# A change to a kernel

A Trainium2 kernel in raw Bass. Each change is traced through the code before it is run; then its result is given, and at the end why.

## The inputs

From the reference program:

~~~python
kernel_name = 'mk_gps_d4_gnn_r32_71f0c4'
~~~

The reference program's inputs, by name, type and shape:

~~~text
x: float32 [625, 512]
src: int32 [10000]
dst: int32 [10000]
edge_attr_8: float32 [10000, 8]
L0_gnn_Wl0: float32 [512, 512]
L0_gnn_bl0: float32 [512]
L0_gnn_Wr0: float32 [512, 512]
L0_gnn_g0: float32 [512]
L0_gnn_b0: float32 [512]
L0_gnn_Wl1: float32 [512, 512]
L0_gnn_bl1: float32 [512]
L0_gnn_Wr1: float32 [512, 512]
L0_gnn_g1: float32 [512]
L0_gnn_b1: float32 [512]
L0_gnn_Wl2: float32 [512, 512]
L0_gnn_bl2: float32 [512]
L0_gnn_Wr2: float32 [512, 512]
L0_gnn_g2: float32 [512]
L0_gnn_b2: float32 [512]
L0_gnn_a_prelu: float32 [1]
L0_mix_w_qkv: float32 [1536, 512]
L0_mix_w_out: float32 [512, 512]
L0_mix_b_out: float32 [512]
L0_ffn_Wr0: float32 [512, 4]
L0_ffn_W1_0: float32 [4, 512, 64]
L0_ffn_b1_0: float32 [4, 64]
L0_ffn_W2_0: float32 [4, 64, 512]
L0_ffn_b2_0: float32 [4, 512]
L0_ffn_Wr1: float32 [512, 8]
L0_ffn_W1_1: float32 [8, 512, 64]
L0_ffn_b1_1: float32 [8, 64]
L0_ffn_W2_1: float32 [8, 64, 512]
L0_ffn_b2_1: float32 [8, 512]
L1_gnn_W_self1: float32 [512, 512]
L1_gnn_W_neigh1: float32 [512, 512]
L1_gnn_b1: float32 [512]
L1_gnn_W_self2: float32 [512, 512]
L1_gnn_W_neigh2: float32 [512, 512]
L1_gnn_b2: float32 [512]
L1_mix_W_in: float32 [512, 512]
L1_mix_b_in: float32 [512]
L1_mix_Wq: float32 [64, 32]
L1_mix_Wk: float32 [64, 32]
L1_mix_Wv: float32 [64, 64]
L1_mix_W_out: float32 [512, 512]
L1_mix_b_out: float32 [512]
L1_ffn_W_f: float32 [1024, 512]
L1_ffn_b_f: float32 [512]
L1_ffn_W_i: float32 [1024, 512]
L1_ffn_b_i: float32 [512]
L1_ffn_W_c: float32 [1024, 512]
L1_ffn_b_c: float32 [512]
L1_ffn_W_o: float32 [1024, 512]
L1_ffn_b_o: float32 [512]
L2_gnn_Wq: float32 [512, 512]
L2_gnn_bq: float32 [512]
L2_gnn_Wk: float32 [512, 512]
L2_gnn_bk: float32 [512]
L2_gnn_Wv: float32 [512, 512]
L2_gnn_bv: float32 [512]
L2_gnn_Wo: float32 [512, 512]
L2_gnn_bo: float32 [512]
L2_mix_w_qkv: float32 [512, 1536]
L2_mix_w_proj: float32 [512, 512]
L2_mix_b_proj: float32 [512]
L2_ffn_gate_w: float32 [8, 512]
L2_ffn_w1: float32 [8, 512, 128]
L2_ffn_b1: float32 [8, 128]
L2_ffn_w2: float32 [8, 128, 512]
L2_ffn_b2: float32 [8, 512]
L2_ffn_sw1: float32 [512, 512]
L2_ffn_sb1: float32 [512]
L2_ffn_sw2: float32 [512, 512]
L2_ffn_sb2: float32 [512]
L3_gnn_W1: float32 [512, 256]
L3_gnn_b1: float32 [256]
L3_gnn_W2: float32 [256, 512]
L3_gnn_b2: float32 [512]
L3_gnn_Wg: float32 [512, 256]
L3_gnn_att_src: float32 [2, 128]
L3_gnn_att_dst: float32 [2, 128]
L3_gnn_bias_g: float32 [256]
L3_gnn_W3: float32 [256, 512]
L3_gnn_b3: float32 [512]
L3_mix_Wq: float32 [512, 512]
L3_mix_bq: float32 [512]
L3_mix_Wk: float32 [512, 512]
L3_mix_bk: float32 [512]
L3_mix_Wv: float32 [512, 512]
L3_mix_bv: float32 [512]
L3_mix_Wo: float32 [512, 512]
L3_mix_bo: float32 [512]
L3_mix_gamma: float32 [512]
L3_mix_beta: float32 [512]
L3_ffn_router_w: float32 [512, 8]
L3_ffn_router_b: float32 [8]
L3_ffn_Wi: float32 [8, 512, 2048]
L3_ffn_Wh: float32 [8, 512, 2048]
L3_ffn_b: float32 [8, 2048]
L3_ffn_Wo: float32 [8, 512, 512]
L3_ffn_bo: float32 [8, 512]
~~~

## The kernel

This version passes the check below. Parts that the changes do not touch are left out, as marked.

~~~python
from contextlib import ExitStack
import concourse.bass as bass
from concourse import mybir
F32 = mybir.dt.float32
BF16 = mybir.dt.bfloat16
F16 = mybir.dt.float16
I32 = mybir.dt.int32
U32 = mybir.dt.uint32
ALU = mybir.AluOpType
ACT = mybir.ActivationFunctionType
AX_X = mybir.AxisListType.X
LAST = 8
DONE = {1: "L0.done", 2: "F1.y", 3: "L1.done", 4: "L1f.hs", 5: "L2.done", 6: "L2f.eo1", 7: "L3.done", 8: "L3f.y7"}
N = 625
NT = 5
R = N // NT
D = 512
KC = D // 128
E = 10000
ET = 80
EP = E // ET
H = 8
BIG = 1.0e30
RING = 4
LS_FILL = 8
SLOTS = 4
ROWS = {
# ... lines 28 to 37 left out
ROW_HALVES = sorted(ROWS)
NROWS = max(len(x) for x in ROWS.values())
EBIAS = {2: ["L0_ffn_b2_0", "L0_ffn_b2_1"], 6: ["L2_ffn_b2"], 8: ["L3_ffn_bo"]}
COLS = [("L1_mix_b_in", 4), ("L1_ffn_b_f", 4), ("L1_ffn_b_i", 4), ("L1_ffn_b_o", 4), ("L1_ffn_b_c", 4),
# ... lines 42 to 47 left out
NCOLS = _n
WEIGHTS = [
# ... lines 50 to 81 left out
TILES = [
# ... lines 83 to 118 left out
MADE = [
# ... lines 120 to 143 left out
def kind_of(name):
    return name.split(".")[1].rstrip("0123456789")
def network(nc, io, last):
# ... lines 147 to 156 left out
    for name, k, half in MADE:
# ... lines 158 to 164 left out
    with ExitStack() as ctx:
        def sb(name, shape, dt=F32):
            return ctx.enter_context(nc.sbuf_tensor(name, shape, dt))
        def sem(name):
            return ctx.enter_context(nc.semaphore(name))
        PS = ctx.enter_context(nc.psum_tensor("PS", [128, SLOTS, 1024], F32))
        PSF = PS[:, :, :].rearrange("p s n -> p (s n)")
        ring = sb("ring", [128, RING, 2048])
        BUF = sb("BUF", [128, 10 * 2560])
        X = sb("X", [128, NT, D])
        AC = sb("AC", [128, NT, N])
        AH = sb("AH", [128, NT, N])
# ... lines 177 to 193 left out
        nw = sb("nw", [128, 4, NT])
        nwi = sb("nwi", [128, NT], I32)
        sm = sb("sm", [128, 12, NT, 8])
        smr = sb("smr", [128, 6, NT, 8])
        den = sb("den", [128, NT, 8])
        small = sb("small", [128, 64])
        ls_parts = sb("ls_parts", [128, KC, 32], BF16)
        ls_act = sb("ls_act", [128, 16])
        ls_gate = sb("ls_gate", [128, 20])
        ls_pr = sb("ls_pr", [128, 8])
        ls_2c = sb("ls_2c", [128, 4])
        ls_th = sb("ls_th", [128, 4])
        ls_rest = sb("ls_rest", [128, 4])
        ls_h2 = sb("ls_h2", [128, 4])
        def B(n, count=1):
            return BUF[:, n * 2560:(n + count) * 2560]
        def rowsof(ap, w=D):
            return ap[0:R, 0:NT * w].rearrange("p (t f) -> p t f", t=NT)
        def colsof(ap, k=KC):
            return ap[:, 0:k * N].rearrange("p (c n) -> p c n", c=k)
# ... lines 214 to 223 left out
        out_done = sem("out_done")
        dve_step = sem("dve_step")
        act_step = sem("act_step")
        pool_step = sem("pool_step")
        l1_hot = sem("l1_hot")
        l1_used = sem("l1_used")
        ls_full = sem("ls_full")
        ls_pre = sem("ls_pre")
        ls_sig = sem("ls_sig")
        ls_cell = sem("ls_cell")
        ls_tanh = sem("ls_tanh")
        ls_h = sem("ls_h")
        ls_part = sem("ls_part")
        rk_hot = sem("rk_hot")
        rk_seen = sem("rk_seen")
        rk_cum = sem("rk_cum")
        rk_pos = sem("rk_pos")
        rk_put = sem("rk_put")
        attr_in = sem("attr_in")
# ... lines 243 to 257 left out
        sorted_d = nc.dram_tensor("sorted_edges", (E + 1, 10), F32).ap()
        q_d = nc.dram_tensor("q_nodes", (N, D), F32).ap()
        k_d = nc.dram_tensor("k_nodes", (N, D), F32).ap()
        v_d = nc.dram_tensor("v_nodes", (N, D), F32).ap()
        block = ctx.enter_context(nc.Block())
        def full(stage, i):
            return tile_full, first[stage][0] + i + 1
        def evacd(stage, i=None):
            g0, k = first[stage]
            who, n = evac_at[g0 + (k - 1 if i is None else i)]
            return evac[who], n
        def made(name, n=None):
            kind = kind_of(name)
            k = [m[1] for m in MADE if m[0] == name][0]
            return made_sem[kind], made_at[name] + (k if n is None else n)
        def slot(stage, i):
            return PS[:, (first[stage][0] + i) % SLOTS, :]
        def bank(stage, i):
            return slot(stage, i)[:, 0:512]
        def half_done(half):
            return evacd(DONE[half]) if DONE[half] in first else made(DONE[half])
        def rows_ready(half):
            return rows_in, 16 * (ROW_HALVES.index(half) + 1)
        def ebias_ready(half):
            return ebias_in, 16 * (sorted(EBIAS).index(half) + 1)
        emitted = {}
        def make(ins, name):
            emitted[name] = emitted.get(name, 0) + 1
            ins.then_inc(made_sem[kind_of(name)], 1)
        def took(ins, stage, i):
            emitted[stage] = emitted.get(stage, 0) + 1
            assert emitted[stage] == i + 1
            ins.then_inc(evac[evac_at[first[stage][0] + i][0]], 1)
        def weight(name):
            n = weight_at[name]
            _, k, w, _ = weights[n]
            return ring[:, n % RING, 0:k * w].rearrange("p (k w) -> p k w", k=k)
        def weight_ready(name):
            n = weight_at[name]
            return weight_in[n % RING], 16 * (n // RING + 1)
        class Steps:
            def __init__(self, eng, s):
                self.eng, self.sem, self.n = eng, s, 0
            def done(self, ins):
                self.n += 1
                ins.then_inc(self.sem, 1)
                return self.n
            def after(self, n=None):
                self.eng.wait_ge(self.sem, self.n if n is None else n)
# ... lines 307 to 348 left out
        og = rowsof(B(5), 256)
        sd = sb("sd", [128, 4, NT])
        mxc = sb("mxc", [128, 2, NT])
        lx = AH[:, :, :].rearrange("p a b -> p (a b)")[:, 0:KC * N].rearrange("p (c n) -> p c n", c=KC)
        ls_out = colsof(B(0))
        ls_w = BUF[:, 2560:2560 + 12288].bitcast(BF16).rearrange("p (s j c n) -> p s j c n", s=3, j=4, c=KC)
        ls_turn = BUF[:, 2560 + 12288:2560 + 12800]
        ls_gx = BUF[:, 6 * 2560:6 * 2560 + 16 * N].rearrange("p (g n) -> p g n", g=16)
        ls_sum = PS[:, 0, 0:512]
        @block.sync
        def _(sp):
            with nc.allow_non_contiguous_dma("layouts"):
                sp.dma_start(src_i[0:EP, :, :], io["edges"]).then_inc(edges_in, 16)
                sp.dma_start(X[0:R, :, :], io["x"].rearrange("(t p) f -> p t f", p=R)).then_inc(x_in, 16)
                sp.dma_start(cols[:, :], io["cols"]).then_inc(consts_in, 16)
                sp.dma_start(wr[:, :, :, :], io["routers"]).then_inc(consts_in, 16)
                for n, (name, k, w, user) in enumerate(weights):
                    if n >= RING:
                        old = weights[n - RING][3]
                        if old.startswith("split"):
                            sp.wait_ge(*made("L1f.split", int(old[5:]) + 1))
                        else:
                            sp.wait_ge(*full(old, first[old][1] - 1))
                    sp.dma_start(ring[:, n % RING, 0:k * w].rearrange("p (k w) -> p k w", k=k),
                                 io[name]).then_inc(weight_in[n % RING], 16)
            sp.wait_ge(*half_done(last))
            sp.dma_start(io["out"].rearrange("(t p) f -> p t f", p=R), X[0:R, :, :]).then_inc(out_done, 16)
            sp.wait_ge(out_done, 16)
        @block.gpsimd
        def _(pool):
# ... lines 379 to 392 left out
            def mins(layer):
                tq, tk = colsof(tmpB), rowsof(tmpB)
                for c in range(KC):
                    pool.wait_ge(*evacd(layer + ".q", c))
                    make(nc.gpsimd.tensor_scalar(tq[:, c, :], qT[:, c, :], 0.0, None, ALU.min), layer + ".qmin")
                pool.wait_ge(*made(layer + ".qfm"))
                for t in range(NT):
                    pool.wait_ge(*evacd(layer + ".k", t))
                    make(nc.gpsimd.tensor_scalar(tk[:, t, :], kR[:, t, :], 0.0, None, ALU.min), layer + ".kmin")
            def load_rows(half):
                if half > 1:
                    pool.wait_ge(*half_done(half - 1))
                k = len(ROWS[half]) * D
                j = ROW_HALVES.index(half)
                pool.dma_start(rows[:, :, :].rearrange("p a b -> p (a b)")[:, 0:k],
                               io["rows"][j:j + 1, 0:k].to_broadcast([128, k])).then_inc(rows_in, 16)
                if half in EBIAS:
                    j = sorted(EBIAS).index(half)
                    pool.dma_start(eb[:, :, :], io["ebias"][j]).then_inc(ebias_in, 16)
# ... lines 412 to 428 left out
            if last >= 4:
# ... lines 430 to 435 left out
                st.done(nc.gpsimd.affine_select(out=tri, in_=tri, compare_op=ALU.is_gt, fill=0.0, base=0,
                                                pattern=[[1, EP]], channel_multiplier=-1))
                pool.wait_ge(*evacd("L1f.gx3"))
                pool.dma_start(attr[0:EP, :], io["attr"]).then_inc(attr_in, 16)
                st.after()
# ... lines 441 to 452 left out
                def scatter(it, u):
                    rk.tensor_copy(idx_stage[0:EP, u:u + 1], place[0:EP, bass.ds(it * 2 + u, 1)]).then_inc(staged, 1)
                    rk.tensor_copy(row_stage[0:EP, u, :], table[0:EP, bass.ds(it * 2 + u, 1), :]).then_inc(staged, 1)
                    pool.wait_ge(staged, it * 4 + (2 * u + 2))
                    pool.sem_inc(sent, 1)
                    pool.indirect_dma_start(sorted_d, bass.IndirectOffsetOnAxis(ap=idx_stage[0:EP, u:u + 1], axis=0),
                                            row_stage[0:EP, u, :], None).then_inc(scattered[u], 16)
# ... lines 460 to 465 left out
            if last >= 5:
# ... lines 467 to 480 left out
                def gather_qk(it, u):
                    for j in range(2):
                        rk.tensor_copy(idx_stage[0:EP, 2 * u + j:2 * u + j + 1],
                                       eidx[0:EP, j, bass.ds(it * 4 + u, 1)]).then_inc(qk_staged, 1)
                    pool.wait_ge(qk_staged, it * 8 + (2 * u + 2))
                    pool.sem_inc(sent, 1)
                    for j, (to, of) in enumerate(((gat_q, q_d), (gat_k, k_d))):
                        pool.indirect_dma_start(to[u], None, of, bass.IndirectOffsetOnAxis(
                            ap=idx_stage[0:EP, 2 * u + j:2 * u + j + 1], axis=0)).then_inc(qk_in[u], 16)
# ... lines 490 to 496 left out
                def gather_v(it, u):
                    rk.tensor_copy(idx_stage[0:EP, 2 * u:2 * u + 1],
                                   eidx[0:EP, 1, bass.ds(it * 2 + u, 1)]).then_inc(v_staged, 1)
                    pool.wait_ge(v_staged, it * 2 + (u + 1))
                    pool.sem_inc(sent, 1)
                    pool.indirect_dma_start(gat_v[u], None, v_d, bass.IndirectOffsetOnAxis(
                        ap=idx_stage[0:EP, 2 * u:2 * u + 1], axis=0)).then_inc(v_in[u], 16)
# ... lines 504 to 521 left out
        def _(pe):
            def begin(stage, i):
                g = first[stage][0] + i
                if g >= SLOTS:
                    who, n = evac_at[g - SLOTS]
                    pe.wait_ge(evac[who], n)
                return slot(stage, i)
            def mm_all(out, terms, stop_inc=True):
                for j, (a, b) in enumerate(terms):
                    ins = nc.tensor.matmul(out, a, b, start=(j == 0), stop=(j == len(terms) - 1))
                return ins
            def rows_stage(stage, terms, w=D):
                for t in range(NT):
                    o = begin(stage, t)
                    mm_all(o[0:R, 0:w], terms(t)).then_inc(tile_full, 1)
            def halves_stage(stage, c, terms, parts=128):
                o = begin(stage, c)
                for a, b in ((0, 512), (512, N)):
                    ins = mm_all(o[0:parts, a:b], terms(a, b))
                ins.then_inc(tile_full, 1)
            def dense_rows(stage, pairs, k=KC, w=D, extra=None):
                rows_stage(stage, lambda t: [(a[:, c, t * R:(t + 1) * R], b[:, c, 0:w]) for a, b in pairs
                                             for c in range(k)] + (extra(t) if extra else []), w)
            def dense_cols(stage, a, b, outs, k=KC):
                for o in range(outs):
                    halves_stage(stage, o, lambda lo, hi: [(b[:, c, 128 * o:128 * o + 128], a[:, c, lo:hi])
                                                           for c in range(k)])
            def turn_rows(stage, a, ready, k=KC):
                for t in range(NT):
                    o = begin(stage, t)
                    ready(t)
                    for c in range(k):
                        ins = nc.tensor.transpose(o[:, c * R:(c + 1) * R], a[:, t, 128 * c:128 * c + 128],
                                                  ident[0:R, 0:R])
                    ins.then_inc(tile_full, 1)
            def aggregate(stage, h):
                for c in range(KC):
                    halves_stage(stage, c, lambda lo, hi: [(h[:, t, 128 * c:128 * c + 128], AH[0:R, t, lo:hi])
                                                           for t in range(NT)])
# ... lines 561 to 589 left out
            def pieces():
                for s in range(NT):
                    a = 0
                    while a < N:
                        c = s * N + a
                        b = min(N, a + 512 - c % 512)
                        yield s, a, b, c
                        a = b
# ... lines 598 to 615 left out
            def conv(L, i, h, ht):
                aggregate(f"{L}.agg{i}", h)
                pe.wait_ge(*weight_ready(f"L0_gnn_Wl{i}"))
                pe.wait_ge(*weight_ready(f"L0_gnn_Wr{i}"))
                pe.wait_ge(*evacd(f"{L}.agg{i}"))
                dense_rows(f"{L}.conv{i}", [(agT, weight(f"L0_gnn_Wl{i}")), (ht, weight(f"L0_gnn_Wr{i}"))])
            def qkv(L):
                pe.wait_ge(*weight_ready(L + "_wq"))
                dense_cols(L + ".q", xnT, weight(L + "_wq"), KC)
                pe.wait_ge(*weight_ready(L + "_wk"))
                dense_rows(L + ".k", [(xnT, weight(L + "_wk"))])
                pe.wait_ge(*weight_ready(L + "_wv"))
                dense_rows(L + ".v", [(xnT, weight(L + "_wv"))])
            def att_out(L):
                turn_rows(L + ".oT", oR, lambda t: pe.wait_ge(*evacd(L + ".num", t)))
                pe.wait_ge(*evacd(L + ".oT"))
                pe.wait_ge(*weight_ready(L + "_wo"))
                dense_rows(L + ".out", [(oT, weight(L + "_wo"))])
# ... lines 634 to 645 left out
            def router(stage, a, which, n):
                o = begin(stage, 0)
                for t in range(NT):
                    ins = mm_all(o[0:R, n * t:n * t + n], [(a[:, c, t * R:(t + 1) * R], wr[:, which, c, 0:n])
                                                          for c in range(KC)])
                ins.then_inc(tile_full, 1)
            def turn_probs(stage, a, n):
                o = begin(stage, 0)
                for t in range(NT):
                    ins = nc.tensor.transpose(o[0:n, 128 * t:128 * t + R], a[0:R, t, 0:n], ident[0:R, 0:R])
                ins.then_inc(tile_full, 1)
# ... lines 657 to 746 left out
            if last >= 4:
                turn_rows("L1f.xnT", xn, lambda t: pe.wait_ge(*made("L1f.xn", t + 1)))
                o = begin("sort.deg", 0)
                pe.wait_ge(*made("sort.srcdeg"))
# ... lines 751 to 753 left out
                ins.then_inc(tile_full, 1)
                pe.wait_ge(*evacd("L1f.xnT"))
                for j, gname in enumerate("ifoc"):
                    pe.wait_ge(*weight_ready("L1_wx_" + gname))
                    dense_cols(f"L1f.gx{j}", lx, weight("L1_wx_" + gname), KC)
                pe.wait_ge(*evacd("L1f.gx3"))
                pe.wait_ge(*made("L1f.split"))
                pe.wait_ge(*made("sort.offs"))
                pe.wait_ge(*made("sort.consts"))
                pe.wait_ge(*evacd("sort.deg"))
                pe.sem_inc(rk_cum, 1)
                def step(t):
                    pe.wait_ge(ls_h, t * 3 + 3)
                    for c in range(KC):
                        for s in range(3):
                            for j in range(4):
                                ins = nc.tensor.matmul(ls_sum[32 * j:32 * j + 32, :], ls_parts[:, c, :],
                                                       ls_w[:, s, j, c, :], start=(c == 0 and s == 0),
                                                       stop=(c == KC - 1 and s == 2))
                    ins.then_inc(ls_full, 1)
                def fill(k):
                    for _ in range(k):
                        nc.tensor.matmul(PS[:, 3, 0:512], ls_w[:, 0, 0, 0, 0:128], ls_w[:, 0, 0, 0, :],
                                         start=True, stop=True)
                def rank(it, u):
                    pe.wait_ge(rk_hot, it * 2 + (u + 1))
                    pe.wait_ge(rk_seen, it * 2 + (u + 1))
                    pe.wait_ge(rk_pos, it * 2 + (u + 1))
                    for a, b in ((0, 512), (512, N)):
                        ins = mm_all(PS[0:EP, 1 + u, a:b], [(row0, offs_hi[:, a:b]), (row0, offs_lo[:, a:b]),
                                                            (oneb, seen[u][:, a:b]), (tri, hot_rank[u][:, a:b])])
                    ins.then_inc(rk_cum, 1)
                with pe.Fori(0, ET // 2) as it:
                    for u in range(2):
                        step(it * 2 + u)
                        rank(it, u)
                        fill(LS_FILL - 4)
                with pe.Fori(ET, N) as t:
                    step(t)
                    fill(LS_FILL)
                pe.wait_ge(ls_h, 3 * N + 3)
                for t in range(NT):
                    o = begin("L1f.hs", t)
                    for c in range(KC):
                        ins = nc.tensor.transpose(o[0:R, 128 * c:128 * c + 128], ls_out[:, c, t * R:(t + 1) * R],
                                                  ident[:, :])
                    ins.then_inc(tile_full, 1)
# ... lines 801 to 896 left out
                def spread(stage, j, column):
                    o = begin(stage, j)
                    for t in range(NT):
                        ins = nc.tensor.matmul(o[0:R, 128 * t:128 * t + R], column(t).to_broadcast([R, R]),
                                               ident[0:R, 0:R], start=True, stop=True)
                    ins.then_inc(tile_full, 1)
# ... lines 903 to 946 left out
        def _(act):
            st = Steps(act, act_step)
            def copy_rows(stage, dst, w=D, n=NT):
                for t in range(n):
                    act.wait_ge(*full(stage, t))
                    took(nc.scalar.activation(dst(t), bank(stage, t)[0:R, 0:w], ACT.Copy), stage, t)
            def copy_turned(stage, dst, k=KC):
                for t in range(NT):
                    act.wait_ge(*full(stage, t))
                    took(nc.scalar.activation(dst[:, :, t * R:(t + 1) * R],
                                              bank(stage, t)[:, 0:k * R].rearrange("p (c n) -> p c n", c=k),
                                              ACT.Copy), stage, t)
            def copy_cols(stage, dst, n, func=ACT.Copy, scale=1.0, bias=None):
                for c in range(n):
                    act.wait_ge(*full(stage, c))
                    kw = {"bias": bias(c)} if bias else {}
                    took(nc.scalar.activation(dst(c), slot(stage, c)[:, 0:N], func, scale=scale, **kw), stage, c)
            def exps(L):
                tq, tk = colsof(tmpB), rowsof(tmpB)
                for c in range(KC):
                    act.wait_ge(*made(L + ".qmin", c + 1))
                    make(nc.scalar.activation(tq[:, c, :], tq[:, c, :], ACT.Exp), L + ".qexp")
                for t in range(NT):
                    act.wait_ge(*made(L + ".kmin", t + 1))
                    make(nc.scalar.activation(tk[:, t, :], tk[:, t, :], ACT.Exp), L + ".kexp")
            hT, agT = colsof(B(3)), colsof(B(4))
# ... lines 973 to 983 left out
            def copy_probs(stage, n):
                act.wait_ge(*full(stage, 0))
                took(nc.scalar.activation(combT[0:n, :].rearrange("e (t p) -> e t p", t=NT),
                                          slot(stage, 0)[0:n, 0:640].rearrange("e (t p) -> e t p", t=NT)[:, :, 0:R],
                                          ACT.Copy), stage, 0)
            def exp_small(L, n):
                act.wait_ge(*made(L + ".sub"))
                make(nc.scalar.activation(sm[0:R, 1, :, 0:n], sm[0:R, 1, :, 0:n], ACT.Exp), L + ".pexp")
            if last >= 2:
# ... lines 993 to 1001 left out
            if last >= 3:
                copy_turned("L1.xnT", xnT)
                copy_cols("L1.agg0", lambda c: agT[:, c, :], KC)
                act.wait_ge(consts_in, 2 * 16)
                cb = COL_AT["L1_mix_b_in"]
                copy_cols("L1.xm", lambda c: colsof(B(6))[:, c, :], KC, ACT.Identity,
# ... lines 1008 to 1010 left out
                for t in range(NT):
                    act.wait_ge(*evacd("L1.mq", t))
                    make(nc.scalar.activation(mqR[:, t, :], mqR[:, t, :], ACT.Exp), "L1.pexp")
                copy_cols("L1.mk", lambda c: mkT[:, c, :], 2)
                copy_rows("L1.mv", lambda t: rowsof(B(9))[:, t, :])
                act.wait_ge(*made("L1.kneg"))
                for c in range(2):
                    make(nc.scalar.activation(mkT[:, c, :], mkT[:, c, :], ACT.Exp, bias=small[:, 12 + c:13 + c],
# ... lines 1019 to 1024 left out
                copy_turned("L1.oT", colsof(B(9)))
            if last >= 4:
                copy_turned("L1f.xnT", lx)
                act.wait_ge(*made("L1f.halfbias"))
                for j, gname in enumerate("ifoc"):
                    cb = COL_AT["L1_ffn_b_" + gname]
                    copy_cols(f"L1f.gx{j}", lambda c: ls_gx[:, 4 * j + c, :], KC, ACT.Identity,
                              scale=1.0 if gname == "c" else 0.5, bias=lambda c: cols[:, cb + c:cb + c + 1])
                with act.Fori(0, N) as t:
                    act.wait_ge(ls_pre, t + 1)
                    nc.scalar.activation(ls_gate[:, 0:16], ls_act[:, :], ACT.Tanh).then_inc(ls_sig, 1)
                    act.wait_ge(ls_cell, t * 2 + 2)
                    nc.scalar.activation(ls_th[:, :], ls_2c[:, :], ACT.Tanh, scale=0.5).then_inc(ls_tanh, 1)
            if last >= 5:
                copy_turned("L2.xnT", xnT)
                copy_cols("L2.q", lambda c: qT[:, c, :], KC)
                copy_rows("L2.k", lambda t: kR[:, t, :])
                copy_rows("L2.v", lambda t: vR[:, t, :])
                exps("L2")
                copy_turned("L2.oT", oT)
                act.wait_ge(*evacd("L2.out"))
                for j in range(20):
                    act.wait_ge(*full("L2.lT", j))
                    took(nc.scalar.activation(lrow.rearrange("h (p t) -> h t p", t=ET)[:, 4 * j:4 * j + 4, :],
                                              bank("L2.lT", j)[0:8, 0:500].rearrange("h (q p) -> h q p", q=4),
                                              ACT.Copy), "L2.lT", j)
                act.wait_ge(*evacd("L2.mR"))
                make(nc.scalar.activation(logit[0:EP, :, :], logit[0:EP, :, :], ACT.Exp), "L2.pexp")
                copy_turned("L2.yT", colsof(B(4)))
            def col(name, c):
                return cols[:, COL_AT[name] + c:COL_AT[name] + c + 1]
# ... lines 1056 to 1063 left out
            if last >= 7:
# ... lines 1065 to 1067 left out
                for t in range(NT):
                    act.wait_ge(*full("L3.xp", t))
                    took(nc.scalar.activation(xp[:, t, :, 0:128], bank("L3.xp", t)[0:R, 0:256].rearrange(
                        "p (h f) -> p h f", h=2), ACT.Copy), "L3.xp", t)
                def copy_spread(stage, n, dst):
                    for j in range(n):
                        act.wait_ge(*full(stage, j))
                        took(nc.scalar.activation(dst(j).rearrange("p (t n) -> p t n", t=NT),
                                                  slot(stage, j)[0:R, 0:640].rearrange("p (t n) -> p t n", t=NT)[:, :, 0:R],
                                                  ACT.Copy), stage, j)
                copy_spread("L3.sdB", 4, lambda j: sB[:, j, :])
                copy_spread("L3.mxB", 2, lambda j: mB[:, j, :])
                for j in range(10):
                    act.wait_ge(*made("L3.sub", j + 1))
                    make(nc.scalar.activation(pT[:, j, :], pT[:, j, :], ACT.Exp), "L3.pexp")
                copy_turned("L3.gT", colsof(B(3), 2), 2)
# ... lines 1084 to 1086 left out
            if last >= 8:
# ... lines 1088 to 1090 left out
                for e in range(8):
                    if e:
                        act.wait_ge(*made(f"L3f.hid{e - 1}"))
                    for b, x, at, func in ((2, "i", 0, ACT.Sigmoid), (3, "g", 8, ACT.Tanh), (4, "o", 12, ACT.Sigmoid)):
                        copy_cols(f"L3f.{x}{e}", lambda c: colsof(B(b))[:, c, :], KC, func,
                                  bias=lambda c: col("L3_ffn_b", 16 * e + at + c))
                    act.wait_ge(*made(f"L3f.cell{e}"))
                    make(nc.scalar.activation(colsof(B(2)), colsof(B(2)), ACT.Tanh), f"L3f.tc{e}")
        @block.vector
        def _(dve):
            st = Steps(dve, dve_step)
            V = nc.vector
            def row(name, w=D):
                for names in ROWS.values():
                    if name in names:
                        return rows[0:R, names.index(name), 0:w]
# ... lines 1107 to 1122 left out
            def normalize(src, put):
                for t in range(NT):
                    st.done(V.bn_stats(stats[0:R, t, :], src[:, t, :]))
                st.after()
                for t in range(NT):
                    st.done(V.bn_aggr(mv[0:R, t, :], stats[0:R, t, :]))
                st.after()
                st.done(V.tensor_scalar(nw[0:R, 0, :], mv[0:R, :, 1], 1e-5, None, ALU.add))
                st.after()
                y = rsqrt()
                for t in range(NT):
                    put(t, mv[0:R, t, 0:1], y[:, t:t + 1])
            Xr = X[0:R, :, :]
            def norm_x(stage, dst=None):
                d = xn if dst is None else dst
                normalize(Xr, lambda t, m, r: make(V.tensor_scalar(d[:, t, :], Xr[:, t, :], m, r, ALU.subtract, ALU.mult),
                                                   stage + ".xn"))
# ... lines 1140 to 1146 left out
            def one_hot(it, u):
                V.tensor_scalar(hot[0:EP, 2 * u * 1024:2 * u * 1024 + N], iota[0:EP, :],
                                ids[0:EP, 0, bass.ds(it * 2 + u, 1)], None, ALU.is_equal)
                V.tensor_scalar(hot[0:EP, (2 * u + 1) * 1024:(2 * u + 1) * 1024 + N], iota[0:EP, :],
                                ids[0:EP, 1, bass.ds(it * 2 + u, 1)], None, ALU.is_equal).then_inc(l1_hot, 1)
            for u in range(2):
                one_hot(0, u)
# ... lines 1154 to 1174 left out
            def feature_maps(L):
                tq, tk = colsof(tmpB), rowsof(tmpB)
                for c in range(KC):
                    dve.wait_ge(*made(L + ".qexp", c + 1))
                    make(V.scalar_tensor_tensor(qT[:, c, :], qT[:, c, :], 0.0, tq[:, c, :], ALU.max, ALU.add), L + ".qfm")
                for t in range(NT):
                    dve.wait_ge(*made(L + ".kexp", t + 1))
                    make(V.scalar_tensor_tensor(kR[:, t, :], kR[:, t, :], 0.0, tk[:, t, :], ALU.max, ALU.add), L + ".kfm")
# ... lines 1183 to 1194 left out
                def put(t, m, r):
                    st.done(V.tensor_scalar(u5[:, t, :], u5[:, t, :], m, r, ALU.subtract, ALU.mult))
# ... lines 1197 to 1265 left out
            def bc(ap, n):
                return ap.unsqueeze(2).to_broadcast([R, NT, n])
# ... lines 1268 to 1305 left out
            def over_sum(L, dst, src, n, tiny=0.0):
                st.done(V.reduce_sum(smr[0:R, 2, :, 0], src, AX_X))
                st.after()
                if tiny:
                    st.done(V.tensor_scalar(smr[0:R, 2, :, 0], smr[0:R, 2, :, 0], tiny, None, ALU.add))
                    st.after()
                st.done(V.reciprocal(smr[0:R, 3, :, 0], smr[0:R, 2, :, 0]))
                st.after()
                make(V.tensor_tensor(dst, src, bc(smr[0:R, 3, :, 0], n), ALU.mult), L + ".prob") if L else \
                    st.done(V.tensor_tensor(dst, src, bc(smr[0:R, 3, :, 0], n), ALU.mult))
            def level(lv, n):
                L = f"F{lv}"
# ... lines 1318 to 1391 left out
            if last >= 4:
# ... lines 1393 to 1410 left out
                                st.done(ins)
                        st.after()
                        if s < 2:
                            for q in range(4):
                                st.done(V.tensor_tensor(quarter[q], quarter[q], part[s][q], ALU.subtract))
                            st.after()
                V.memset(ls_gate[:, 16:20], 0.0).then_inc(ls_cell, 1)
                V.memset(ls_parts[:, :, :], 0.0).then_inc(ls_h, 3)
                dve.wait_ge(*full("sort.deg", 0))
                took(V.tensor_copy(cnt_src.rearrange("p (t n) -> p t n", t=NT),
                                   slot("sort.deg", 0)[0:R, 0:640].rearrange("p (t n) -> p t n", t=NT)[:, :, 0:R]), "sort.deg", 0)
                dve.wait_ge(*evacd("sort.deg"))
                st.done(V.memset(zeros, 0.0))
                st.after()
# ... lines 1425 to 1436 left out
                def rank_hot(it, u):
                    V.tensor_scalar(hot_rank[u], iota[0:EP, :], ids[0:EP, 0, bass.ds(it * 2 + u, 1)], None,
                                    ALU.is_equal).then_inc(rk_hot, 1)
                def rank_place(it, u):
                    dve.wait_ge(rk_hot, it * 2 + (u + 1))
                    dve.wait_ge(rk_cum, it * 2 + (u + 2))
                    dve.wait_ge(rk_pos, it * 2 + (u + 2))
                    V.tensor_tensor_reduce(out=junk[u], in0=hot_rank[u], in1=PS[0:EP, 1 + u, 0:N], scale=1.0, scalar=0.0,
                                           op0=ALU.mult, op1=ALU.add, accum_out=small[0:EP, 42 + u:43 + u]).then_inc(rk_pos, 1)
                    dve.wait_ge(rk_pos, it * 2 + (u + 3))
                    V.tensor_copy(place_f[0:EP, bass.ds(it * 2 + u, 1)], small[0:EP, 42 + u:43 + u]).then_inc(rk_put, 1)
                def step(t):
                    dve.wait_ge(ls_full, t + 1)
                    V.transpose(ls_turn, ls_sum).then_inc(ls_part, 1)
                    dve.wait_ge(ls_part, t * 6 + 1)
                    V.reduce_sum(ls_act[:, :], ls_turn.rearrange("p (g s) -> p g s", s=32)[:, :, 0:3],
                                 AX_X).then_inc(ls_part, 1)
                    dve.wait_ge(ls_part, t * 6 + 2)
                    V.tensor_tensor(ls_act[:, :], ls_act[:, :], ls_gx[:, :, bass.ds(t, 1)].rearrange("p g o -> p (g o)"),
                                    ALU.add).then_inc(ls_pre, 1)
                    dve.wait_ge(ls_cell, t * 2 + 1)
                    dve.wait_ge(ls_sig, t + 1)
                    V.scalar_tensor_tensor(ls_pr[:, :], ls_gate[:, 0:8], 1.0, ls_gate[:, 12:20],
                                           ALU.add, ALU.mult).then_inc(ls_part, 1)
                    dve.wait_ge(ls_part, t * 6 + 3)
                    V.tensor_tensor(ls_2c[:, :], ls_pr[:, 0:4], ls_pr[:, 4:8], ALU.add).then_inc(ls_cell, 1)
                    dve.wait_ge(ls_cell, t * 2 + 2)
                    V.tensor_scalar(ls_gate[:, 16:20], ls_2c[:, :], 0.5, None, ALU.mult).then_inc(ls_cell, 1)
                    out_t = ls_out[:, :, bass.ds(t, 1)].rearrange("p c o -> p (c o)")
                    dve.wait_ge(ls_tanh, t + 1)
                    V.scalar_tensor_tensor(ls_parts[:, :, 0], ls_gate[:, 8:12], 1.0, ls_th[:, :],
                                           ALU.add, ALU.mult).then_inc(ls_h, 1)
                    V.scalar_tensor_tensor(ls_h2[:, :], ls_gate[:, 8:12], 1.0, ls_th[:, :],
                                           ALU.add, ALU.mult).then_inc(ls_part, 1)
                    dve.wait_ge(ls_h, t * 3 + 4)
                    dve.wait_ge(ls_part, t * 6 + 4)
                    V.tensor_tensor(ls_parts[:, :, 1], ls_h2[:, :], ls_parts[:, :, 0], ALU.subtract).then_inc(ls_h, 1)
                    V.tensor_tensor(ls_rest[:, :], ls_h2[:, :], ls_parts[:, :, 0], ALU.subtract).then_inc(ls_part, 1)
                    dve.wait_ge(ls_h, t * 3 + 5)
                    dve.wait_ge(ls_part, t * 6 + 5)
                    V.tensor_tensor(ls_parts[:, :, 2], ls_rest[:, :], ls_parts[:, :, 1], ALU.subtract).then_inc(ls_h, 1)
                    V.tensor_copy(out_t, ls_h2[:, :]).then_inc(ls_part, 1)
                dve.wait_ge(*evacd("L1f.gx3"))
                for u in range(2):
                    rank_hot(0, u)
                    step(u)
                    rank_place(0, u)
                with dve.Fori(1, ET // 2) as it:
                    for u in range(2):
                        dve.wait_ge(rk_seen, it * 2 + u)
# ... lines 1487 to 1492 left out
                make(V.tensor_scalar(place[0:EP, :], place_f[0:EP, :], 1.0, None, ALU.add), "sort.place")
                st.done(V.tensor_copy(table[0:EP, :, 0:2], ids[0:EP, :, :].rearrange("p j t -> p t j")))
                st.after()
                make(V.tensor_copy(table[0:EP, :, 2:10], attr[0:EP, :].rearrange("p (t c) -> p t c", c=8)), "sort.table")
                with dve.Fori(ET, N) as t:
                    step(t)
                dve.wait_ge(ls_part, 6 * N)
                for t in range(NT):
                    dve.wait_ge(*full("L1f.hs", t))
                    took(V.scalar_tensor_tensor(Xr[:, t, :], bank("L1f.hs", t)[0:R, :], 0.5, Xr[:, t, :],
                                                ALU.mult, ALU.add), "L1f.hs", t)
                dve.wait_ge(*evacd("L1f.hs"))
            if last >= 5:
                norm_x("L2")
# ... lines 1507 to 1521 left out
                with dve.Fori(0, ET // 4) as it:
                    for u in range(4):
# ... lines 1524 to 1526 left out
                        V.reduce_sum(logit[0:EP, bass.ds(it * 4 + u, 1), :].rearrange("p o h -> p (o h)"),
                                     prod.rearrange("p (h d) -> p h d", h=H), AX_X).then_inc(qk_prod, 1)
                        dve.wait_ge(qk_prod, it * 4 + (u + 1))
                make(V.scalar_tensor_tensor(logit[0:EP, :, :], logit[0:EP, :, :], 0.125, sorted_e[0:EP, 1:ET + 1, 2:10],
# ... lines 1531 to 1550 left out
                def weigh(it, u):
                    p = logit[0:EP, bass.ds(it * 2 + u, 1), :].rearrange("p o h -> p (o h)")
                    V.tensor_scalar(hot_s[u], iota[0:EP, :], sorted_e[0:EP, bass.ds(it * 2 + (u + 1), 1), 0], None,
                                    ALU.is_equal).then_inc(pv_ready, 1)
                    V.tensor_copy(pv[u][:, 512:520], p).then_inc(pv_ready, 1)
                    dve.wait_ge(v_in[u], it * 16 + 16)
                    V.tensor_tensor(pv[u][:, 0:512].rearrange("p (h d) -> p h d", h=H),
                                    gat_v[u].rearrange("p (h d) -> p h d", h=H),
                                    p.unsqueeze(2).to_broadcast([EP, H, 64]), ALU.mult).then_inc(pv_ready, 1)
                    dve.wait_ge(pv_ready, it * 6 + (3 * u + 3))
                    V.memset(small[0:1, 40 + u:41 + u], 0.0).then_inc(v_used, 1)
# ... lines 1562 to 1682 left out
                def put3(t, m, r):
                    st.done(V.tensor_scalar(u5[:, t, :], u5[:, t, :], m, r, ALU.subtract, ALU.mult))
# ... lines 1685 to 1709 left out
                def add_expert(e):
                    before = "L3f.b" if e == 0 else f"L3f.y{e - 1}"
                    for t in range(NT):
                        dve.wait_ge(*full(f"L3f.y{e}", t))
                        dve.wait_ge(*evacd(before, t))
                        took(V.scalar_tensor_tensor(Xr[:, t, :], bank(f"L3f.y{e}", t)[0:R, :], comb[:, t, e:e + 1],
                                                    Xr[:, t, :], ALU.mult, ALU.add), f"L3f.y{e}", t)
# ... lines 1717 to 1729 left out
def kernel(**inputs):
# ... lines 1731 to 1734 left out
    def chunked(w):
        k = w.shape[0] // 128
        return np.ascontiguousarray(w.reshape(k, 128, w.shape[1]).transpose(1, 0, 2))
# ... lines 1738 to 1773 left out
    for n, half in enumerate(ROW_HALVES):
# ... lines 1775 to 1790 left out
    for n, half in enumerate(sorted(EBIAS)):
# ... lines 1792 to 1799 left out
    for name, v in arrays.items():
        v = np.ascontiguousarray(v)
        fed["in_" + name] = v
        io[name] = nc.dram_tensor("in_" + name, v.shape, mybir.dt.from_np(v.dtype), kind="ExternalInput").ap()
    io["out"] = nc.dram_tensor("result", (N, D), F32, kind="ExternalOutput").ap()
# ... lines 1805 to 1808 left out
~~~

## The check

Each version is built for the chip and then run in the instruction-level simulator with its race detector on. The run must end, and the outputs must be finite and agree with the reference within bounds. A version can fail by a data race, a semaphore race, a deadlock, NaN or inf, wrong values, a read of memory that it has not written, or a refusal by the build. The simulator fills memory that was never written with NaN and refuses most reads of bytes that still belong to an earlier tile.

## Change 1, to the kernel above

~~~diff
--- before.py
+++ after.py
@@ -197,14 +197,12 @@
         smr = sb("smr", [128, 6, NT, 8])
         den = sb("den", [128, NT, 8])
         small = sb("small", [128, 64])
-        ls_parts = sb("ls_parts", [128, KC, 32], BF16)
-        ls_act = sb("ls_act", [128, 16])
-        ls_gate = sb("ls_gate", [128, 20])
-        ls_pr = sb("ls_pr", [128, 8])
-        ls_2c = sb("ls_2c", [128, 4])
-        ls_th = sb("ls_th", [128, 4])
-        ls_rest = sb("ls_rest", [128, 4])
-        ls_h2 = sb("ls_h2", [128, 4])
+        ls_parts = sb("ls_parts", [128, KC, 4])
+        ls_act = sb("ls_act", [128, 2, 8])
+        ls_gate = sb("ls_gate", [128, 2, 10])
+        ls_pr = sb("ls_pr", [128, 2, 4])
+        ls_th = sb("ls_th", [128, 2, 2])
+        ls_turn = sb("ls_turn", [128, 16, 33])
         def B(n, count=1):
             return BUF[:, n * 2560:(n + count) * 2560]
         def rowsof(ap, w=D):
@@ -227,13 +225,18 @@
         pool_step = sem("pool_step")
         l1_hot = sem("l1_hot")
         l1_used = sem("l1_used")
-        ls_full = sem("ls_full")
-        ls_pre = sem("ls_pre")
-        ls_sig = sem("ls_sig")
-        ls_cell = sem("ls_cell")
-        ls_tanh = sem("ls_tanh")
-        ls_h = sem("ls_h")
-        ls_part = sem("ls_part")
+        ls_full = [sem(f"ls_full{f}") for f in range(2)]
+        ls_turned = [sem(f"ls_turned{f}") for f in range(2)]
+        ls_pre = [sem(f"ls_pre{f}") for f in range(2)]
+        ls_sig = [sem(f"ls_sig{f}") for f in range(2)]
+        ls_prod = [sem(f"ls_prod{f}") for f in range(2)]
+        ls_cell = [sem(f"ls_cell{f}") for f in range(2)]
+        ls_tanh = [sem(f"ls_tanh{f}") for f in range(2)]
+        ls_high = [sem(f"ls_high{f}") for f in range(2)]
+        ls_mid = [sem(f"ls_mid{f}") for f in range(2)]
+        ls_h = [sem(f"ls_h{f}") for f in range(2)]
+        ls_gxin = sem("ls_gxin")
+        ls_kept = sem("ls_kept")
         rk_hot = sem("rk_hot")
         rk_seen = sem("rk_seen")
         rk_cum = sem("rk_cum")
@@ -352,9 +355,10 @@
         lx = AH[:, :, :].rearrange("p a b -> p (a b)")[:, 0:KC * N].rearrange("p (c n) -> p c n", c=KC)
         ls_out = colsof(B(0))
         ls_w = BUF[:, 2560:2560 + 12288].bitcast(BF16).rearrange("p (s j c n) -> p s j c n", s=3, j=4, c=KC)
-        ls_turn = BUF[:, 2560 + 12288:2560 + 12800]
         ls_gx = BUF[:, 6 * 2560:6 * 2560 + 16 * N].rearrange("p (g n) -> p g n", g=16)
-        ls_sum = PS[:, 0, 0:512]
+        ls_half = ls_w.rearrange("p s q c (j f n) -> p s q c j f n", j=4, f=2)
+        ls_sum = [PS[:, 0, 512 * f:512 * f + 256] for f in range(2)]
+        ls_cut = ls_parts[:, :, :].bitcast(BF16)
         @block.sync
         def _(sp):
             with nc.allow_non_contiguous_dma("layouts"):
@@ -763,14 +767,20 @@
                 pe.wait_ge(*evacd("sort.deg"))
                 pe.sem_inc(rk_cum, 1)
                 def step(t):
-                    pe.wait_ge(ls_h, t * 3 + 3)
-                    for c in range(KC):
-                        for s in range(3):
-                            for j in range(4):
-                                ins = nc.tensor.matmul(ls_sum[32 * j:32 * j + 32, :], ls_parts[:, c, :],
-                                                       ls_w[:, s, j, c, :], start=(c == 0 and s == 0),
-                                                       stop=(c == KC - 1 and s == 2))
-                    ins.then_inc(ls_full, 1)
+                    def half(f, chunks):
+                        for c in chunks:
+                            for s in range(3):
+                                for q in range(4):
+                                    ins = nc.tensor.matmul(ls_sum[f][32 * q:32 * q + 3, :].rearrange("p (j n) -> p j n", j=4),
+                                                           ls_cut[:, c, 1:6:2], ls_half[:, s, q, c, :, f, :],
+                                                           start=(c == 0 and s == 0), stop=(c == KC - 1 and s == 2))
+                        return ins
+                    pe.wait_ge(ls_h[0], t + 1)
+                    half(0, (0, 1))
+                    half(1, (0, 1))
+                    pe.wait_ge(ls_h[1], t + 1)
+                    half(0, (2, 3)).then_inc(ls_full[0], 1)
+                    half(1, (2, 3)).then_inc(ls_full[1], 1)
                 def fill(k):
                     for _ in range(k):
                         nc.tensor.matmul(PS[:, 3, 0:512], ls_w[:, 0, 0, 0, 0:128], ls_w[:, 0, 0, 0, :],
@@ -791,7 +801,7 @@
                 with pe.Fori(ET, N) as t:
                     step(t)
                     fill(LS_FILL)
-                pe.wait_ge(ls_h, 3 * N + 3)
+                pe.wait_ge(ls_kept, N + 1)
                 for t in range(NT):
                     o = begin("L1f.hs", t)
                     for c in range(KC):
@@ -1028,13 +1038,36 @@
                 act.wait_ge(*made("L1f.halfbias"))
                 for j, gname in enumerate("ifoc"):
                     cb = COL_AT["L1_ffn_b_" + gname]
-                    copy_cols(f"L1f.gx{j}", lambda c: ls_gx[:, 4 * j + c, :], KC, ACT.Identity,
+                    copy_cols(f"L1f.gx{j}", lambda c: ls_gx[:, 8 * (c // 2) + 2 * j + c % 2, :], KC, ACT.Identity,
                               scale=1.0 if gname == "c" else 0.5, bias=lambda c: cols[:, cb + c:cb + c + 1])
-                with act.Fori(0, N) as t:
-                    act.wait_ge(ls_pre, t + 1)
-                    nc.scalar.activation(ls_gate[:, 0:16], ls_act[:, :], ACT.Tanh).then_inc(ls_sig, 1)
-                    act.wait_ge(ls_cell, t * 2 + 2)
-                    nc.scalar.activation(ls_th[:, :], ls_2c[:, :], ACT.Tanh, scale=0.5).then_inc(ls_tanh, 1)
+                def put_gx(t):
+                    nc.scalar.activation(ls_turn[:, :, 0], ls_gx[:, :, bass.ds(t, 1)].rearrange("p g o -> p (g o)"),
+                                         ACT.Copy).then_inc(ls_gxin, 1)
+                def gates(f, t):
+                    act.wait_ge(ls_pre[f], t + 1)
+                    nc.scalar.activation(ls_gate[:, f, 0:8], ls_act[:, f, :], ACT.Tanh).then_inc(ls_sig[f], 1)
+                def cell(f, t):
+                    act.wait_ge(ls_cell[f], t + 2)
+                    nc.scalar.activation(ls_th[:, f, :], ls_gate[:, f, 8:10], ACT.Tanh, scale=0.5).then_inc(ls_tanh[f], 1)
+                def keep(t):
+                    act.wait_ge(ls_high[1], t + 1)
+                    nc.scalar.activation(ls_out[:, :, bass.ds(t, 1)].rearrange("p c o -> p (c o)"), ls_parts[:, :, 0],
+                                         ACT.Copy).then_inc(ls_kept, 1)
+                act.wait_ge(*evacd("L1f.gx3"))
+                act.wait_ge(ls_cell[1], 1)
+                put_gx(0)
+                with act.Fori(0, N - 1) as t:
+                    gates(0, t)
+                    cell(0, t)
+                    gates(1, t)
+                    put_gx(t + 1)
+                    cell(1, t)
+                    keep(t)
+                gates(0, N - 1)
+                cell(0, N - 1)
+                gates(1, N - 1)
+                cell(1, N - 1)
+                keep(N - 1)
             if last >= 5:
                 copy_turned("L2.xnT", xnT)
                 copy_cols("L2.q", lambda c: qT[:, c, :], KC)
@@ -1414,8 +1447,9 @@
                             for q in range(4):
                                 st.done(V.tensor_tensor(quarter[q], quarter[q], part[s][q], ALU.subtract))
                             st.after()
-                V.memset(ls_gate[:, 16:20], 0.0).then_inc(ls_cell, 1)
-                V.memset(ls_parts[:, :, :], 0.0).then_inc(ls_h, 3)
+                V.memset(ls_gate[:, :, :], 0.0).then_inc(ls_cell[0], 1)
+                V.memset(ls_turn[:, :, :], 0.0).then_inc(ls_cell[1], 1)
+                V.memset(ls_parts[:, :, :], 0.0).then_inc(ls_kept, 1)
                 dve.wait_ge(*full("sort.deg", 0))
                 took(V.tensor_copy(cnt_src.rearrange("p (t n) -> p t n", t=NT),
                                    slot("sort.deg", 0)[0:R, 0:640].rearrange("p (t n) -> p t n", t=NT)[:, :, 0:R]), "sort.deg", 0)
@@ -1445,38 +1479,45 @@
                                            op0=ALU.mult, op1=ALU.add, accum_out=small[0:EP, 42 + u:43 + u]).then_inc(rk_pos, 1)
                     dve.wait_ge(rk_pos, it * 2 + (u + 3))
                     V.tensor_copy(place_f[0:EP, bass.ds(it * 2 + u, 1)], small[0:EP, 42 + u:43 + u]).then_inc(rk_put, 1)
+                def turn(f, t):
+                    dve.wait_ge(ls_full[f], t + 1)
+                    V.transpose(ls_turn[:, 8 * f:8 * f + 8, 1:33], ls_sum[f].rearrange("p (g n) -> p g n", g=8)
+                                ).then_inc(ls_turned[f], 1)
+                def gather(f, t):
+                    dve.wait_ge(ls_turned[f], t + 1)
+                    V.reduce_sum(ls_act[:, f, :], ls_turn[:, 8 * f:8 * f + 8, 0:4], AX_X).then_inc(ls_pre[f], 1)
+                def state(f, t):
+                    dve.wait_ge(ls_sig[f], t + 1)
+                    V.scalar_tensor_tensor(ls_pr[:, f, :], ls_gate[:, f, 0:4], 1.0, ls_gate[:, f, 6:10],
+                                           ALU.add, ALU.mult).then_inc(ls_prod[f], 1)
+                    dve.wait_ge(ls_prod[f], t + 1)
+                    V.scalar_tensor_tensor(ls_gate[:, f, 8:10], ls_pr[:, f, 2:4], 0.5, ls_pr[:, f, 0:2],
+                                           ALU.mult, ALU.add).then_inc(ls_cell[f], 1)
+                def hidden(f, t):
+                    k = slice(2 * f, 2 * f + 2)
+                    dve.wait_ge(ls_tanh[f], t + 1)
+                    if f == 0:
+                        dve.wait_ge(ls_kept, t + 1)
+                    V.scalar_tensor_tensor(ls_parts[:, k, 0], ls_gate[:, f, 4:6], 1.0, ls_th[:, f, :],
+                                           ALU.add, ALU.mult).then_inc(ls_high[f], 1)
+                    dve.wait_ge(ls_high[f], t + 1)
+                    V.tensor_tensor(ls_parts[:, k, 1], ls_parts[:, k, 0], ls_cut[:, k, 1], ALU.subtract).then_inc(ls_mid[f], 1)
+                    dve.wait_ge(ls_mid[f], t + 1)
+                    V.tensor_tensor(ls_parts[:, k, 2], ls_parts[:, k, 1], ls_cut[:, k, 3], ALU.subtract).then_inc(ls_h[f], 1)
                 def step(t):
-                    dve.wait_ge(ls_full, t + 1)
-                    V.transpose(ls_turn, ls_sum).then_inc(ls_part, 1)
-                    dve.wait_ge(ls_part, t * 6 + 1)
-                    V.reduce_sum(ls_act[:, :], ls_turn.rearrange("p (g s) -> p g s", s=32)[:, :, 0:3],
-                                 AX_X).then_inc(ls_part, 1)
-                    dve.wait_ge(ls_part, t * 6 + 2)
-                    V.tensor_tensor(ls_act[:, :], ls_act[:, :], ls_gx[:, :, bass.ds(t, 1)].rearrange("p g o -> p (g o)"),
-                                    ALU.add).then_inc(ls_pre, 1)
-                    dve.wait_ge(ls_cell, t * 2 + 1)
-                    dve.wait_ge(ls_sig, t + 1)
-                    V.scalar_tensor_tensor(ls_pr[:, :], ls_gate[:, 0:8], 1.0, ls_gate[:, 12:20],
-                                           ALU.add, ALU.mult).then_inc(ls_part, 1)
-                    dve.wait_ge(ls_part, t * 6 + 3)
-                    V.tensor_tensor(ls_2c[:, :], ls_pr[:, 0:4], ls_pr[:, 4:8], ALU.add).then_inc(ls_cell, 1)
-                    dve.wait_ge(ls_cell, t * 2 + 2)
-                    V.tensor_scalar(ls_gate[:, 16:20], ls_2c[:, :], 0.5, None, ALU.mult).then_inc(ls_cell, 1)
-                    out_t = ls_out[:, :, bass.ds(t, 1)].rearrange("p c o -> p (c o)")
-                    dve.wait_ge(ls_tanh, t + 1)
-                    V.scalar_tensor_tensor(ls_parts[:, :, 0], ls_gate[:, 8:12], 1.0, ls_th[:, :],
-                                           ALU.add, ALU.mult).then_inc(ls_h, 1)
-                    V.scalar_tensor_tensor(ls_h2[:, :], ls_gate[:, 8:12], 1.0, ls_th[:, :],
-                                           ALU.add, ALU.mult).then_inc(ls_part, 1)
-                    dve.wait_ge(ls_h, t * 3 + 4)
-                    dve.wait_ge(ls_part, t * 6 + 4)
-                    V.tensor_tensor(ls_parts[:, :, 1], ls_h2[:, :], ls_parts[:, :, 0], ALU.subtract).then_inc(ls_h, 1)
-                    V.tensor_tensor(ls_rest[:, :], ls_h2[:, :], ls_parts[:, :, 0], ALU.subtract).then_inc(ls_part, 1)
-                    dve.wait_ge(ls_h, t * 3 + 5)
-                    dve.wait_ge(ls_part, t * 6 + 5)
-                    V.tensor_tensor(ls_parts[:, :, 2], ls_rest[:, :], ls_parts[:, :, 1], ALU.subtract).then_inc(ls_h, 1)
-                    V.tensor_copy(out_t, ls_h2[:, :]).then_inc(ls_part, 1)
+                    dve.wait_ge(ls_gxin, t + 1)
+                    turn(0, t)
+                    gather(0, t)
+                    turn(1, t)
+                    state(0, t)
+                    gather(1, t)
+                    hidden(0, t)
+                    state(1, t)
+                    hidden(1, t)
                 dve.wait_ge(*evacd("L1f.gx3"))
+                dve.wait_ge(ls_kept, 1)
+                for f in range(2):
+                    V.memset(ls_sum[f], 0.0).then_inc(ls_h[f], 1)
                 for u in range(2):
                     rank_hot(0, u)
                     step(u)
@@ -1496,7 +1537,6 @@
                 make(V.tensor_copy(table[0:EP, :, 2:10], attr[0:EP, :].rearrange("p (t c) -> p t c", c=8)), "sort.table")
                 with dve.Fori(ET, N) as t:
                     step(t)
-                dve.wait_ge(ls_part, 6 * N)
                 for t in range(NT):
                     dve.wait_ge(*full("L1f.hs", t))
                     took(V.scalar_tensor_tensor(Xr[:, t, :], bank("L1f.hs", t)[0:R, :], 0.5, Xr[:, t, :],
~~~

### Trace

1. Hunks in order.
   - Buffers: `ls_parts` becomes F32 [128,4,4]. `ls_act`, `ls_gate`, `ls_pr` and `ls_th` gain a half index. `ls_2c`, `ls_rest` and `ls_h2` go. `ls_turn` becomes its own [128,16,33].
   - Semaphores: seven go and 22 arrive (ten pairs, `ls_gxin`, `ls_kept`).
   - Views: `ls_half` over `ls_w`, `ls_sum[f]` in PS slot 0 at columns 0 and 512, and `ls_cut`, a BF16 view of `ls_parts`.
   - PE `step`: four `half` calls, M=3, 256 columns. The final wait moves to `ls_kept`.
   - ACT: `ls_gx` is reordered; `put_gx`, `gates`, `cell` and `keep` replace the old loop.
   - DVE: three memsets, then `turn`, `gather`, `state`, `hidden`, memsets of `ls_sum`; the `ls_part` wait at the end goes.

2. Are the two halves the right columns? Old group g was 4·gate+c, 32 columns each. `(j f n)` with j=4, f=2, n=64 splits 512 into gate, c//2, and (c%2, 32). Half f therefore has groups 2·gate+c%2, eight of them. `ls_gx[:, 8 * (c // 2) + 2 * j + c % 2, :]` uses the same order, and `ls_turn[:, 8 * f:8 * f + 8, ...]` picks it. With order i,f,o,c the slots are i 0:2, f 2:4, o 4:6, c 6:8, cell 8:10. The mapping is consistent, and `hidden` returns chunks 2f and 2f+1.

3. Is the cell arithmetic kept? `ls_pr` is (tanh+1) times columns 6:10: 2σ(i)·g in 0:2, and 2σ(f)·S in 2:4 with S the stored state. The new state is 0.5·pr[2:4]+pr[0:2]. With S=2c this gives 2σ(f)c+2σ(i)g, which is 2c again, and `cell` applies scale 0.5. The old code stored c and 2c separately, so the value is equal. The output stays 2h, as the final 0.5 in `L1f.hs` requires.

4. Does the bit view split h correctly? Each F32 word has two BF16 halves, the upper one at the odd index. `ls_cut[:, k, 1]` is h truncated, part 1 is the exact remainder, `ls_cut[:, k, 3]` its truncation, part 2 the rest. `1:6:2` selects indices 1, 3, 5. Three 8-bit pieces hold 24 bits, so precision is at least that of the old split. The start address is a multiple of two bytes, as the Trainium skill's SBUF page asks of an operand.

5. Are rows 3..31 of each quadrant written before the transpose reads them? The matmuls write only `32 * q:32 * q + 3`. `V.memset(ls_sum[f], 0.0)` writes all 128 rows of both 256-column regions first, and `ls_h[f]` orders PE behind it. The Trainium skill's PSUM page says a first matmul clears written-bits, not data, in the bank and quadrants it touches, so rows 3..31 stay zero. Only columns 1:4 of the turned block feed `gather` anyway.

6. Do interleaved groups clear each other? Slot 0 is 1024 fp32, two banks; f=0 is in bank 0 and f=1 in bank 1. Each quadrant starts once at c=0,s=0 in its own bank. The split at chunk 2 therefore leaves the other accumulation alone. Rank uses slots 1 and 2, fill slot 3.

7. Initial values. DVE's memsets give `ls_cell[0]`=1, `ls_cell[1]`=1, `ls_kept`=1, and the `ls_sum` memsets give `ls_h[f]`=1. Could ACT's `gates(0,0)` overlap the full memset of `ls_gate`? ACT never waits for `ls_cell[0]`≥1 first. It does wait `ls_cell[1]`≥1, the next DVE memset on a FIFO queue, and then `ls_pre[0]`≥1, issued after DVE itself passed `ls_kept`≥1. The kernel's `one_hot` also lets the second write's increment cover the first. `put_gx(0)` waits for `ls_cell[1]`≥1 too, so the zeroing cannot erase gx.

8. First trip, t=0. PE passes `ls_h[0]`≥1 and `ls_h[1]`≥1; `ls_full` becomes 1 and 1. DVE has `ls_gxin`≥1, turns 0, gathers 0, turns 1. ACT `gates(0)`; DVE `state(0)` makes `ls_cell[0]`=2; `cell(0)` wants t+2=2. DVE `gather(1)`, ACT `gates(1)`, `put_gx(1)`. `hidden(0)` wants `ls_kept`≥1, gives `ls_h[0]`=2; `state(1)`, `cell(1)`, `hidden(1)` give `ls_h[1]`=2; `keep(0)` makes `ls_kept`=2. No cyclic wait appears.

9. Middle trip, t=100. PE needs `ls_h`≥101, set by step 99's `hidden`. Overwriting `ls_sum[1]` is behind `turn(1,99)`, because DVE passed `ls_turned[1]`≥100 in `gather(1,99)` before `hidden(0,99)`. `hidden(0,100)` overwrites chunks 0 and 1 after `ls_full[0]`≥101; PE issued both readers of those chunks earlier, and the skill's TensorE page says matmuls complete in program order. `hidden(1,100)` overwrites chunks 2 and 3 after `ls_full[1]`≥101. Reads by `keep(99)` are closed by `ls_kept`≥101 in `hidden(0,100)`, ahead of both halves.

10. Does `put_gx(101)` hit a pending read? It follows `gates(1,100)`, which waits `ls_pre[1]`≥101, so both gathers have read column 0. `turn(0,101)` waits for `ls_gxin`≥102. Also `ls_gate` 8:10 is rewritten only after `ls_tanh` of the prior step, and `ls_gate` 0:8 after the next `ls_pre`. The old `ls_cell` wait before `state` is replaced by the `ls_tanh` chain.

11. `keep(t)` runs beside DVE's writes of part 1 in the same rows. Bytes 0-3 and 4-7 of each group are distinct, so no byte is shared. Chunks 0 and 1 are covered, since DVE passed `ls_high[0]`≥t+1 before issuing the `ls_high[1]` write.

12. Last trip, t=624. The ACT loop ends at 623 with `put_gx(624)`, so `ls_gxin`=625, equal to DVE's need. The tail performs step 624, and `ls_kept`=626=N+1 frees PE. PE's `L1f.hs` writes to slot 0 follow `turn(1,624)` through `ls_high[1]` and `keep`. The removed `ls_part` wait protected nothing still read by DVE unordered.

13. Can one wait be met by different increments? `ls_kept` takes one DVE increment and then ACT's; `keep(0)` depends on `hidden(0,0)`, which itself waits `ls_kept`≥1. `ls_cell[1]`=2 cannot come before ACT's wait for 1, since `state(1,0)` needs `ls_gxin`. Each has a forced order.

14. Legality and space. `V.transpose` now writes a [128,8,32] pattern of row step 33 from PSUM; dimensions are multiples of 32 and the output is 4-byte. The Trainium skill does not say whether a stepped output is barred. An M=3 output starts at partitions 0, 32, 64, 96, legal positions. Mixed F32 and BF16 inputs are converted on load. SBUF grows 2368−496=1872 bytes; the total cannot be formed. Fifteen more semaphores cannot be totalled either. Rank-loop lines left out may interact, unseen.

15. Weighing: no race, stall or wrong value follows from the printed lines. The riskiest new access is the whole-quadrant transpose read of three-row matmul output, closed by `V.memset(ls_sum[f], 0.0)`; the stepped transpose output remains a small builder risk. The forecast is a pass.

Verdict before the run: it passes the check (chance of passing: 77 in 100).

### Result

The version failed with a data race.

~~~text
PsumBankConflict: PSUM bank conflict (core 0): PE WRITE(PS) and the earlier DVE WRITE(PS) both use PSUM bank 1, partitions 0-31, and nothing orders them: the earlier instruction is DVE instruction #750 and engine PE is only synchronized with DVE instructions through #749.
Prior Instruction I-7214 : DVE Memset out=[dt.float32@PS_set+512:[[4096, 128], [1, 256]]] mode=Const constant=0  update:S[ls_h1]++1
Current Instruction I-2299 :  PE Matmult out=[dt.float32@PS_set+512:[[4096, 3], [1, 256]]] in=[dt.bfloat16@BUF_set+5184:[[51200, 128], [128, 4], [1, 64]], dt.bfloat16@ls_parts_set+1:[[32, 128], [2, 3]]] start_tensor_calc=True stop_tensor_calc=False tile_size=(128, 32) tile_position=(0, 0) 
~~~

## Trying a fix

The message names a PE matmul writing PSUM bank 1, partitions 0-31, while DVE memset #750 of `PS_set+512`, which raises `ls_h1`, is unordered; PE is synchronized only through #749. The loop `V.memset(ls_sum[f], 0.0).then_inc(ls_h[f], 1)` clears half 0 first, then half 1. At t=0, the changed `step` waits only for `ls_h[0]`>=1, runs `half(0, (0, 1))`, then starts `half(1, (0, 1))` before `pe.wait_ge(ls_h[1], t + 1)`. That early `half(1, (0, 1))` sets the fault off. PE must see the second memset before its first write there. One wait before the loops supplies this and keeps the interleaving. Later trips need none: `gather(1, t - 1)` waits for the turn of bank 1 before `hidden(0, t - 1)` raises `ls_h[0]`.

~~~diff
--- before.py
+++ after.py
@@ -767,4 +767,5 @@
                 pe.wait_ge(*evacd("sort.deg"))
                 pe.sem_inc(rk_cum, 1)
+                pe.wait_ge(ls_h[1], 1)
                 def step(t):
                     def half(f, chunks):
~~~

The new wait puts both `ls_sum` memsets before PE's first recurrent matmul. DVE reaches them after `L1f.gx3` and its own setup, without needing a recurrent matmul, so no cycle is added. The next `ls_h[1]` increment depends on that matmul, so the wait is not racy. No count or space changes. Remaining risks are the strided transpose output and second faults in left-out lines; the printed chains otherwise close, so a pass is more likely. Chance of passing: 82 in 100.

The patched version passed the check.

The passing run confirms that the early `half(1, (0, 1))` was the only fault this check had to report; the patched version was not run on a chip. The patch cures the fault and keeps all of change 1. It gives up only a possible overlap of `half(0, (0, 1))` with the bank 1 memset on the first trip. The same wait directly before `half(1, (0, 1))` would keep that overlap; that version was not run.

## Why change 1 failed

The rule comes from the message: a PE write and an earlier DVE write to one PSUM bank and partition range must be ordered.

Before the change no printed memset touched `ls_sum`, and one wait, `pe.wait_ge(ls_h, t * 3 + 3)`, stood before all the matmuls of a step.

A chip would be exposed too: the Trainium skill's PSUM page says two engines on one bank and quadrant at once raise `PSUM_COLLISION`, with colliding writes mostly dropped. Whether the two overlap in time on a chip was not tested.

The trace in hindsight. Step 5 went wrong. It said of `V.memset(ls_sum[f], 0.0)` that "`ls_h[f]` orders PE behind it", without placing each wait against each matmul. Step 8's "PE passes `ls_h[0]`≥1 and `ls_h[1]`≥1" is true, and so is its finding of no cyclic wait, but it leaves out the matmuls that stand between the two waits. Reading the four `half` calls in order at t=0, with each wait at its printed place, would have shown the gap.

Step 9 tested a middle trip correctly, but that trip is protected by `gather(1,99)`, which has no counterpart before t=0. Step 15's claim that no race follows from the printed lines is false. It named that same memset as the line closing the riskiest access; the memset was itself one side of the race. The patched version passed with the stepped transpose output unchanged, so the builder risk that steps 14 and 15 held open did not show.

To carry over. When a change adds an initial PSUM write on one engine and splits the consumer's waits, check for the first trip that a wait which covers each bank's initial write, directly or through a chain of waits, stands before that bank's first matmul, not merely somewhere in the same step.
